# A change to a kernel

A Trainium2 kernel in raw Bass. Each change is traced through the code before it is run; then its result is given, and at the end why.

## The inputs

From the reference program:

~~~python
kernel_name = 'mk_seq_preln_d1_jaxref_r8_41d28f'
_drawn_inputs = setup_inputs
def setup_inputs(seed: int=0):
    np.random.seed(seed)
    _w = jnp.asarray
    def _L0_attn_setup():
        import jax, jax.numpy as jnp
        import numpy as np
        EMBED_DIM = 128
        NUM_HEADS = 8
        NUM_POINTS = 4
        B, N = (4, 1024)
        key = jax.random.key(seed)
        ks = jax.random.split(key, 8)
        C, H, P = (EMBED_DIM, NUM_HEADS, NUM_POINTS)
        sc = 1.0 / np.sqrt(C)
        x = jax.random.normal(ks[0], (B, N, C), dtype=jnp.float32)
        W_off = jax.random.normal(ks[1], (C, H * P * 2), dtype=jnp.float32) * sc
        b_off = jax.random.normal(ks[2], (H * P * 2,), dtype=jnp.float32) * 0.1
        W_attn = jax.random.normal(ks[3], (C, H * P), dtype=jnp.float32) * sc
        b_attn = jax.random.normal(ks[4], (H * P,), dtype=jnp.float32) * 0.1
        W_out = jax.random.normal(ks[5], (C, C), dtype=jnp.float32) * sc
        b_out = jax.random.normal(ks[6], (C,), dtype=jnp.float32) * 0.1
        return {'x': x, 'W_off': W_off, 'b_off': b_off, 'W_attn': W_attn, 'b_attn': b_attn, 'W_out': W_out, 'b_out': b_out}
    _L0_attn_in = _L0_attn_setup()
    def _L0_ffn_setup():
        import jax, jax.numpy as jnp
        import numpy as np
        B, S, D, M, E, K = (2, 256, 128, 176, 8, 2)
        key = jax.random.key(seed)
        k0, k1, k2, k3, k4 = jax.random.split(key, 5)
        scale = 0.02
        return {'x': jax.random.normal(k0, (B, S, D), dtype=jnp.float32), 'w_gate': jax.random.normal(k1, (D, E), dtype=jnp.float32) * scale, 'w_g': jax.random.normal(k2, (E, D, M), dtype=jnp.float32) * scale, 'w_u': jax.random.normal(k3, (E, D, M), dtype=jnp.float32) * scale, 'w_d': jax.random.normal(k4, (E, M, D), dtype=jnp.float32) * scale}
    _L0_ffn_in = _L0_ffn_setup()
    _d = {'L0_attn_x': _L0_attn_in['x'], 'L0_attn_W_off': _L0_attn_in['W_off'], 'L0_attn_b_off': _L0_attn_in['b_off'], 'L0_attn_W_attn': _L0_attn_in['W_attn'], 'L0_attn_b_attn': _L0_attn_in['b_attn'], 'L0_attn_W_out': _L0_attn_in['W_out'], 'L0_attn_b_out': _L0_attn_in['b_out'], 'L0_ffn_w_gate': _L0_ffn_in['w_gate'], 'L0_ffn_w_g': _L0_ffn_in['w_g'], 'L0_ffn_w_u': _L0_ffn_in['w_u'], 'L0_ffn_w_d': _L0_ffn_in['w_d']}
    _x0 = _d['L0_attn_x']
    _d['L0_attn_x'] = jax.random.normal(jax.random.fold_in(jax.random.key(seed), 1), (4, 512, 128), dtype=_x0.dtype)
    del _x0
    return _d
def setup_inputs(seed=0):
    import zlib
    import numpy as np
    out = dict(_drawn_inputs(seed))
    spreads = {}
    factors = {'L0_attn_b_attn': 4.986,
     'L0_attn_b_out': 5.002,
     'L0_ffn_w_gate': 8.0,
     'L0_ffn_w_g': 8.0,
     'L0_ffn_w_u': 8.0,
     'L0_ffn_w_d': 8.0}
    for name, (base, spread) in spreads.items():
        noise = np.random.default_rng([zlib.crc32(name.encode()), seed]).standard_normal(out[name].shape)
        drawn = base * np.exp(spread * noise) if base else spread * noise
        out[name] = jnp.asarray(drawn.astype(out[name].dtype))
    for name, factor in factors.items():
        out[name] = (out[name] * factor).astype(out[name].dtype)
    return out
~~~

## The kernel

This version passes the check below. Parts that the changes do not touch are left out, as marked.

~~~python
import concourse.bass as bass
from concourse import mybir
from contextlib import ExitStack
def deform_attn_then_moe(nc, x, w_off, b_off, w_attn, b_attn, w_out, b_out, w_gate, w_g, w_u, w_d, out):
    fp32, fp32r, bf16, i32 = (mybir.dt.float32, mybir.dt.float32r, mybir.dt.bfloat16, mybir.dt.int32)
    ALU = mybir.AluOpType
    ACT = mybir.ActivationFunctionType
    AX = mybir.AxisListType
    B, N, C = x.shape
    P = 128
    T = N // P
    NE, _, FM = w_g.shape
    HALL = NE * FM
    M = HALL // P
    HP = w_attn.shape[1]
    NP = 4
    NHD = HP // NP
    LO, HI = 16, C // 16
    JL = P // LO
    QL = HP // JL
    PIECES = 3
    GK = 2 * NE
    EPS = 1e-5
    LOWEST = -3.0e38
    LAG = 3
    NH = 3
    NS = 4
# ... lines 28 to 31 left out
    with ctx:
        def sb(name, shape, dt=fp32):
            return ctx.enter_context(nc.sbuf_tensor(name, shape, dt))
        def sem(name):
            return ctx.enter_context(nc.semaphore(name))
# ... lines 37 to 107 left out
        xhi = sb("xhi", [P, 2, N], fp32r)
# ... lines 109 to 130 left out
        def bank(name):
            return ctx.enter_context(nc.psum_tensor(name, [P, 512], fp32))
# ... lines 133 to 139 left out
        st_out, hlo_last = sem("st_out"), sem("hlo_last")
        pool_c, ident_ok, identb_ok, sel_ok, seat_ok, spread_ok, wcat_ok, whi_ok, wlo_ok, cwp_ok, cw_ok, wgt_ok = map(
            sem, ["pool_c", "ident_ok", "identb_ok", "sel_ok", "seat_ok", "spread_ok", "wcat_ok", "whi_ok", "wlo_ok",
                  "cwp_ok", "cw_ok", "wgt_ok"])
        dve, pool = sem("dve"), sem("pool")
        (var_ok, rs_ok, nb_ok, pr_ok, sub_ok, exp_ok, tv_ok, tp_ok, tr_ok, tbd_ok, lo_ok, wt_ok) = map(sem, [
# ... lines 146 to 149 left out
        repp_ok, rep_ok = sem("repp_ok"), sem("rep_ok")
        (varb_ok, rsb_ok, nbb_ok, xn2_ok, xn2p_ok, xhi_ok, xlo_ok, scp_ok, sc_ok, gap_ok, th_ok, g2_ok, gTp_ok,
         gT_ok, y_ok, yp_ok, out_ok) = map(sem, [
             "varb_ok", "rsb_ok", "nbb_ok", "xn2_ok", "xn2p_ok", "xhi_ok", "xlo_ok", "scp_ok", "sc_ok", "gap_ok",
             "th_ok", "g2_ok", "gTp_ok", "gT_ok", "y_ok", "yp_ok", "out_ok"])
        (pg_ok, pu_ok, pw_ok, gw_ok, sg_ok, su_ok, hh_ok, hhi_ok, hlo_ok, dn_ok) = map(sem, [
            "pg_ok", "pu_ok", "pw_ok", "gw_ok", "sg_ok", "su_ok", "hh_ok", "hhi_ok", "hlo_ok", "dn_ok"])
        TURNS = [(0, 1), (1, 2), (2, B)]
        PR_AT = {0: (ps_u[0], 0), 1: (ps_u[1], 0), 2: (ps_y, 0), 3: (ps_y, 256)}
        DIGITS_AT = {b: ps_s for b in range(B)}
        DIGITS_AT[1] = [ps_s[0], ps_s[0]]
        TURN_AT = {b: ps_s[1] for b in range(B)}
        TURN_AT[1] = ps_u[1]
        def turn(b):
            return next(i for i, (b0, b1) in enumerate(TURNS) if b < b1)
        def tiles(b0, b1):
            return slice(b0 * T, b1 * T)
# ... lines 167 to 186 left out
            def link(ins):
                n[0] += 1
                ins.then_inc(pool, 1)
                eng.wait_ge(pool, n[0])
# ... lines 191 to 199 left out
            def rstd(v, m, r, t, ready, count, done):
                eng.wait_ge(ready, count)
                link(eng.tensor_scalar(v[:, t], m[:, t, 1], EPS, None, ALU.add))
                eng.tensor_tensor(r[:, t], v[:, t], mhalf[:, t], ALU.pow).then_inc(done, 1)
            def residual(b):
                t = tiles(b, b + 1)
                if b == 0:
                    eng.wait_ge(ld_bo, 16)
                eng.wait_ge(ld_x[b], 16)
                eng.tensor_tensor(xb[:, t, :], xs[:, t, :], bo[:, :].unsqueeze(1).to_broadcast([P, T, C]),
                                  ALU.add).then_inc(xb_ok, 1)
            def weights_lo(i):
                eng.wait_ge(whi_ok, i + 1)
                eng.tensor_tensor(wlo[:, i, :], raw[:, i, :], whi[:, i, :].bitcast(fp32), ALU.subtract
                                  ).then_inc(wlo_ok, 1)
            def weigh_hi(b):
                eng.wait_ge(eqh_ok, b + 1)
                eng.wait_ge(wt_ok, turn(b) + 1)
                if b >= 1:
                    eng.wait_ge(ss_ok, b)
                eng.tensor_tensor(aw[:, :, :, :], eqh[:, :, :, :],
                                  wt[:, tiles(b, b + 1), :].rearrange("p t (q j) -> p (t q) j", j=JL)
                                  .unsqueeze(2).to_broadcast([P, T * QL, HI, JL]), ALU.mult).then_inc(aw_ok, 1)
# ... lines 223 to 252 left out
        def _(act):
# ... lines 254 to 258 left out
            A = nc.scalar.activation
            def channels(b):
                act.wait_ge(xnp_ok, b + 1)
                A(xnT[:, b, :], ps_g[b % 2][:, :], ACT.Copy).then_inc(xnT_ok, 1)
            def norm1(b):
                act.wait_ge(nb_ok, 1)
                act.wait_ge(xnp_ok, b - 1)
                for t in range(b * T, (b + 1) * T):
                    A(xn[:, t % (2 * T), :], xs[:, t, :], ACT.Identity, bias=nb[:, t:t + 1], scale=rs[:, t:t + 1]
                      ).then_inc(xn_ok, 1)
            def exps(i):
                t = tiles(*TURNS[i])
                act.wait_ge(sub_ok, i + 1)
                A(ex[:, t, :, :], ex[:, t, :, :], ACT.Exp).then_inc(exp_ok, 1)
            def weights_hi(i):
                act.wait_ge(ld_w[i], 16)
                A(whi[:, i, :], raw[:, i, :], ACT.Copy).then_inc(whi_ok, 1)
            def low_T(b):
                act.wait_ge(lop_ok, b + 1)
                if b >= 1:
                    act.wait_ge(repp_ok, QL * b)
                A(loT[:, :], TURN_AT[b][0:HP, 0:256].bitcast(bf16), ACT.Copy).then_inc(loT_ok, 1)
            def digits(b, q0, q1):
                for q in range(q0, q1):
                    act.wait_ge(repp_ok, b * QL + q + 1)
                    if b >= 1 and q == 0:
                        act.wait_ge(oh_ok, b)
                    A(rep[:, q, :], DIGITS_AT[b][q % 2][:, :], ACT.Copy).then_inc(rep_ok, 1)
            def norm2(b, h):
                act.wait_ge(nbb_ok, b)
                act.wait_ge(xn2p_ok, b)
                for t in range(b * T + h * T // 2, b * T + (h + 1) * T // 2):
                    A(xn2[:, t % T, :], x2[:, t, :], ACT.Identity, bias=nbb[:, t:t + 1], scale=rsb[:, t:t + 1]
                      ).then_inc(xn2_ok, 1)
            def x_hi(b):
                act.wait_ge(xn2p_ok, b + 1)
                if b >= 2:
                    act.wait_ge(pu_ok, M * (b - 1))
                A(xhi[:, b % 2, :], ps_s[0][:, :], ACT.Copy).then_inc(xhi_ok, 1)
            def split(b):
                act.wait_ge(gap_ok, b + 1)
                A(th[:, :], gap[:, :], ACT.Tanh, scale=0.5).then_inc(th_ok, 1)
            def gates_T(b):
                act.wait_ge(gTp_ok, b + 1)
                if b >= 2:
                    act.wait_ge(pw_ok, M * (b - 1))
                A(gT[:, b % 2, :], ps_s[1][0:GK, :], ACT.Copy).then_inc(gT_ok, 1)
# ... lines 306 to 324 left out
            def high(j):
                act.wait_ge(hh_ok, j + 1)
                if j >= NS:
                    act.wait_ge(dn_ok, j - NS + 1)
                A(hhi[:, j % NS, :], hh[:, j % NH, :], ACT.Copy).then_inc(hhi_ok, 1)
            def y_out(b):
                act.wait_ge(dn_ok, M * (b + 1))
                if b >= 1:
                    act.wait_ge(yp_ok, b)
                A(ys[:, :], ps_y[:, :], ACT.Copy).then_inc(y_ok, 1)
            def gate(j):
                act.wait_ge(pw_ok, j + 1)
                if j >= 2:
                    act.wait_ge(hh_ok, j - 1)
                A(gw[:, j % 2, :], ps_w[:, :], ACT.Copy).then_inc(gw_ok, 1)
            for b in range(B):
                for m in range(M):
# ... lines 342 to 354 left out
                    if k >= 2:
                        gate(k)
                        high(k - 1)
                    if m == 2 and b >= 1:
                        y_out(b - 1)
                    if b + 1 < B:
                        if m == 0 and b >= 1:
                            digits(b + 1, 2, 4)
                        if m in (5, 5 + 1):
# ... lines 364 to 378 left out
        def _(eng):
            n = [0]
            V = nc.vector
            def did(ins):
                n[0] += 1
                ins.then_inc(dve, 1)
                return n[0]
            def after(step):
                eng.wait_ge(dve, step)
            def link(ins):
                after(did(ins))
            def stats(src, s6, m2, t0, t1):
                for t in range(t0, t1):
                    last = did(V.bn_stats(s6[:, t, :], src[:, t, :]))
                    if t > t0:
                        after(last - 2 if t > t0 + 1 else last - 1)
                        did(V.bn_aggr(m2[:, t - 1, :], s6[:, t - 1, :]))
                after(n[0] - 1)
                return V.bn_aggr(m2[:, t1 - 1, :], s6[:, t1 - 1, :])
            def normalise(dst, src, m2, r, b, done):
                for t in range(b * T, (b + 1) * T):
                    ins = V.tensor_scalar(dst[:, t % dst.shape[1], :], src[:, t, :], m2[:, t, 0:1], r[:, t:t + 1],
                                          ALU.subtract, ALU.mult)
                    ins.then_inc(done, 1)
            def neg_bias(nbias, m2, r, t, ready, count, done):
                eng.wait_ge(ready, count)
                V.scalar_tensor_tensor(out=nbias[:, t], in0=m2[:, t, 0], scalar=-1.0, in1=r[:, t],
                                       op0=ALU.mult, op1=ALU.mult).then_inc(done, 1)
            def norm1(b):
                eng.wait_ge(rs_ok, turn(b) + 1)
                if b >= 2:
                    eng.wait_ge(xnp_ok, b - 1)
                normalise(xn, xs, mv, rs, b, xn_ok)
            def norm2(b):
                eng.wait_ge(rsb_ok, b + 1)
                normalise(xn2, x2, mvb, rsb, b, xn2_ok)
            def project(i):
                b0, b1 = TURNS[i]
                eng.wait_ge(prp_ok, b1)
                u, o = PR_AT[b0]
                nt = (b1 - b0) * T
                V.tensor_tensor(pr[:, tiles(b0, b1), :],
                                u[:, o:o + nt * 2 * HP].rearrange("p (t n) -> p t n", t=nt),
                                bcat[:, :].unsqueeze(1).to_broadcast([P, nt, 2 * HP]), ALU.add).then_inc(pr_ok, 1)
                eng.wait_ge(pr_ok, i + 1)
            step = {}
            def clamp(i):
                t = tiles(*TURNS[i])
                step["cc"] = did(V.tensor_scalar(cc[:, t, :], pr[:, t, 0:HP], C - 1.0, -float(C), ALU.min, ALU.max))
            def magnitude(i):
                t = tiles(*TURNS[i])
                after(step["cc"])
                step["ia"] = did(V.scalar_tensor_tensor(out=ia[:, t, :], in0=cc[:, t, :], scalar=-1.0,
                                                        in1=cc[:, t, :], op0=ALU.mult, op1=ALU.max))
            def to_int(i):
                t = tiles(*TURNS[i])
                after(step["ia"])
                step["ii"] = did(V.tensor_copy(ii[:, t, :], ia[:, t, :]))
                step["ng"] = did(V.tensor_scalar(ng[:, t, :], cc[:, t, :], -1.0, -float(C), ALU.is_le, ALU.mult))
            def rounded_up(i):
                t = tiles(*TURNS[i])
                after(step["ii"])
                step["ig"] = did(V.tensor_tensor(ig[:, t, :], ii[:, t, :], ia[:, t, :], ALU.is_gt))
            def wrap_by(i):
                t = tiles(*TURNS[i])
                after(step["ng"])
                step["fl"] = did(V.tensor_tensor(fl[:, t, :], ii[:, t, :], ng[:, t, :], ALU.add))
            def wrap(i):
                t = tiles(*TURNS[i])
                after(step["fl"])
                step["cc"] = did(V.tensor_tensor(cc[:, t, :], fl[:, t, :], ig[:, t, :], ALU.subtract))
            def index(i):
                t = tiles(*TURNS[i])
                after(step["cc"])
                step["ix"] = did(V.scalar_tensor_tensor(out=ix[:, t, :], in0=cc[:, t, :], scalar=-1.0,
                                                        in1=cc[:, t, :], op0=ALU.mult, op1=ALU.max))
            def high_digit(i):
                t = tiles(*TURNS[i])
                after(step["ix"])
                step["ih"] = did(V.tensor_scalar(ih[:, t, :], ix[:, t, :], 4, None, ALU.arith_shift_right))
            def both_digits(i):
                t = tiles(*TURNS[i])
                after(step["ih"])
                V.scalar_tensor_tensor(out=lo[:, t, :], in0=ih[:, t, :], scalar=-float(LO), in1=ix[:, t, :],
                                       op0=ALU.mult, op1=ALU.add).then_inc(lo_ok, 1)
                V.tensor_copy(hi[:, t, :], ih[:, t, :]).then_inc(hi_ok, 1)
            def logits(t):
                return pr[:, t, HP:2 * HP].rearrange("p t (h q) -> p t h q", q=NP)
            def points_max(i):
                t = tiles(*TURNS[i])
                step["mx"] = did(V.tensor_reduce(mx[:, t, :], logits(t), AX.X, ALU.max))
            def points_sub(i):
                t = tiles(*TURNS[i])
                after(step["mx"])
                nt = t.stop - t.start
                V.tensor_tensor(ex[:, t, :, :], logits(t), mx[:, t, :].unsqueeze(3).to_broadcast([P, nt, NHD, NP]),
                                ALU.subtract).then_inc(sub_ok, 1)
            def points_sum(i):
                t = tiles(*TURNS[i])
                eng.wait_ge(exp_ok, i + 1)
                step["sm"] = did(V.tensor_reduce(sm[:, t, :], ex[:, t, :, :], AX.X, ALU.add))
            def points_inv(i):
                t = tiles(*TURNS[i])
                after(step["sm"])
                step["sm"] = did(V.reciprocal(sm[:, t, :], sm[:, t, :]))
            def points_out(i):
                t = tiles(*TURNS[i])
                after(step["sm"])
                nt = t.stop - t.start
                V.tensor_tensor(wt[:, t, :].rearrange("p t (h q) -> p t h q", q=NP), ex[:, t, :, :],
                                sm[:, t, :].unsqueeze(3).to_broadcast([P, nt, NHD, NP]), ALU.mult
                                ).then_inc(wt_ok, 1)
            def table_in(i):
                b0, b1 = TURNS[i]
                eng.wait_ge(xnT_ok, b1)
                V.tensor_tensor(tv[:, b0:b1, :], own[:, :].unsqueeze(1).to_broadcast([P, b1 - b0, HI]),
                                xnT[:, b0:b1, 0:1].to_broadcast([P, b1 - b0, HI]), ALU.mult).then_inc(tv_ok, 1)
            def table_got(i):
                b0, b1 = TURNS[i]
                eng.wait_ge(tp_ok, i + 1)
                V.tensor_copy(tr[:, b0:b1, 0, :], ps_w[:, b0 * HI:b1 * HI].rearrange("p (b a) -> p b a", a=HI)
                              ).then_inc(tr_ok, 1)
            def table_1(i):
                b0, b1 = TURNS[i]
                eng.wait_ge(tr_ok, i + 1)
                step["t1"] = did(V.tensor_copy(t3[:, b0:b1, 0, :], tr[:, b0:b1, 0, :]))
            def table_rest(i):
                b0, b1 = TURNS[i]
                after(step["t1"])
                step["tr1"] = did(V.tensor_tensor(tr[:, b0:b1, 1, :], tr[:, b0:b1, 0, :], t3[:, b0:b1, 0, :],
                                                  ALU.subtract))
            def table_2(i):
                b0, b1 = TURNS[i]
                after(step["tr1"])
                step["t2"] = did(V.tensor_copy(t3[:, b0:b1, 1, :], tr[:, b0:b1, 1, :]))
            def table_3(i):
                b0, b1 = TURNS[i]
                after(step["t2"])
                step["t3"] = did(V.tensor_tensor(t3[:, b0:b1, 2, :], tr[:, b0:b1, 1, :], t3[:, b0:b1, 1, :],
                                                 ALU.subtract))
            def table_out(i):
                b0, b1 = TURNS[i]
                after(step["t3"])
                k = (b1 - b0) * PIECES
                V.tensor_tensor(tbd[:, b0:b1, :, :, :].rearrange("p b k a j -> p (b k) a j"),
                                own[:, :].unsqueeze(1).unsqueeze(1).to_broadcast([P, k, HI, JL]),
                                t3[:, b0:b1, :, :].rearrange("p b k a -> p (b k) a").unsqueeze(3)
                                .to_broadcast([P, k, HI, JL]), ALU.mult).then_inc(tbd_ok, 1)
            def hi_onehot(b):
                eng.wait_ge(hi_ok, turn(b) + 1)
                if b >= 1:
                    eng.wait_ge(aw_ok, b)
                V.tensor_tensor(eqh[:, :, :, :], row_hi[:, :, :].unsqueeze(1).to_broadcast([P, T * QL, HI, JL]),
                                hi[:, tiles(b, b + 1), :].rearrange("p t (q j) -> p (t q) j", j=JL)
                                .unsqueeze(2).to_broadcast([P, T * QL, HI, JL]), ALU.is_equal).then_inc(eqh_ok, 1)
            def lo_onehot(b):
                eng.wait_ge(rep_ok, QL * (b + 1))
                if b >= 1:
                    eng.wait_ge(look_ok, b * T // 2)
                V.tensor_scalar(oh[:, :, :], rep[:, :, :], col[:, 0:1], None, ALU.is_equal).then_inc(oh_ok, 1)
            def attend(b):
                eng.wait_ge(aw_ok, b + 1)
                w = QL * HI * JL
                for t in range(T):
                    if t % 2 == 0:
                        eng.wait_ge(look_ok, b * T // 2 + t // 2 + 1)
                    ins = V.tensor_tensor_reduce(junk[:, t, :], aw[:, t * QL:(t + 1) * QL, :, :]
                                                 .rearrange("p q a j -> p (q a j)"),
                                                 ps_s[t // 2][:, t % 2 * w:(t % 2 + 1) * w], 1.0, 0.0,
                                                 ALU.mult, ALU.add, ss[:, b * T + t:b * T + t + 1])
                ins.then_inc(ss_ok, 1)
            def add_attention(b):
                eng.wait_ge(ss_ok, b + 1)
                eng.wait_ge(xb_ok, b + 1)
                for u in range(b * T, (b + 1) * T):
                    ins = did(V.scalar_tensor_tensor(out=x2[:, u, :], in0=cw[:, :], scalar=ss[:, u:u + 1],
                                                     in1=xb[:, u, :], op0=ALU.mult, op1=ALU.add))
                step["x2"] = ins
            def stats2(b):
                after(step["x2"])
                stats(x2, st6b, mvb, b * T, (b + 1) * T).then_inc(varb_ok, 1)
            def x_lo(b):
                eng.wait_ge(xhi_ok, b + 1)
                if b >= 2:
                    eng.wait_ge(pu_ok, M * (b - 1))
                V.tensor_tensor(xlo[:, b % 2, :], ps_s[0][:, :], xhi[:, b % 2, :].bitcast(fp32), ALU.subtract
                                ).then_inc(xlo_ok, 1)
            def wide(v):
                return v.unsqueeze(2).to_broadcast([P, T, NE])
# ... lines 568 to 586 left out
            def chosen(b):
                did(V.tensor_tensor(both[:, :, :], key[:, :, :], wide(tkey[:, :, 1]), ALU.is_ge))
                link(V.tensor_tensor(one1[:, :, :], key[:, :, :], wide(tkey[:, :, 0]), ALU.is_ge))
                step["sign"] = did(V.scalar_tensor_tensor(out=sign[:, :, :], in0=one1[:, :, :], scalar=2.0,
                                                          in1=both[:, :, :], op0=ALU.mult, op1=ALU.subtract))
            def gates(b):
                eng.wait_ge(th_ok, b + 1)
                after(step["sign"])
                link(V.tensor_tensor(gs[:, :, :], sign[:, :, :], wide(th[:, :]), ALU.mult))
                link(V.tensor_tensor(gs[:, :, :], gs[:, :, :], both[:, :, :], ALU.add))
                if b >= 1:
                    eng.wait_ge(gTp_ok, b)
                link(V.tensor_scalar(g2[:, :, 0, :], gs[:, :, :], 0.5, None, ALU.mult))
                V.scalar_tensor_tensor(out=g2[:, :, 1, :], in0=gs[:, :, :], scalar=0.5,
                                       in1=g2[:, :, 0, :].bitcast(fp32), op0=ALU.mult, op1=ALU.subtract
                                       ).then_inc(g2_ok, 1)
            def stats1(b):
                eng.wait_ge(ld_x[b], 16)
                return stats(xs, st6, mv, b * T, (b + 1) * T)
# ... lines 606 to 672 left out
            wrap_by(1)
            V.tensor_copy(wgt2[:, 0, :], wgt[:, :]).then_inc(wgt_ok, 1)
            wrap(1)
            table_got(1)
            index(1)
            eng.wait_ge(wgt_ok, 1)
            V.tensor_tensor(wgt2[:, 1, :], wgt[:, :], wgt2[:, 0, :].bitcast(fp32), ALU.subtract).then_inc(wgt_ok, 1)
            table_in(2)
            high_digit(1)
# ... lines 682 to 699 left out
            def emit(b):
                t = tiles(b, b + 1)
                eng.wait_ge(yp_ok, b + 1)
                V.tensor_tensor(x2[:, t, :], ps_s[0][:, :].rearrange("p (t c) -> p t c", t=T), x2[:, t, :], ALU.add
                                ).then_inc(out_ok, 1)
            def up(k):
                eng.wait_ge(sg_ok, k + 1)
                eng.wait_ge(pu_ok, k + 1)
                V.tensor_tensor(su[:, k % NH, :], sg[:, k % 2, :], ps_u[k % 2][:, :], ALU.mult).then_inc(su_ok, 1)
            def gated(k):
                eng.wait_ge(su_ok, k + 1)
                eng.wait_ge(gw_ok, k + 1)
                if k >= NH:
                    eng.wait_ge(hlo_ok, k - NH + 1)
                V.tensor_tensor(hh[:, k % NH, :], su[:, k % NH, :], gw[:, k % 2, :], ALU.mult).then_inc(hh_ok, 1)
            for b in range(B):
                for m in range(M):
                    k = b * M + m
                    if k >= 3:
                        gated(k - 1)
                    up(k)
                    if k == 0:
                        gates(0)
                        V.tensor_scalar(spread[:, :].rearrange("k (e m) -> k e m", e=NE),
                                        row_n[0:GK, 0:NE].unsqueeze(2).to_broadcast([GK, NE, FM]), col[0:GK, 1:2], None,
                                        ALU.is_equal).then_inc(spread_ok, 1)
                    if k == 1:
                        lo_onehot(1)
                        clamp(2)
                    if k == 2:
                        gated(0)
                        gated(1)
                    if b == 0:
                        if m == 1:
                            table_1(2)
                            magnitude(2)
                            table_rest(2)
                            to_int(2)
                        if m == 2:
                            rounded_up(2)
                            wrap_by(2)
                            table_2(2)
                        if m == 3:
                            wrap(2)
                            table_3(2)
                        if m == 4:
                            index(2)
                            points_sum(2)
                        if m == 5:
                            high_digit(2)
                            points_inv(2)
                        if m == 6:
                            both_digits(2)
                            points_out(2)
                        if m == 7:
                            table_out(2)
                    if b + 1 < B:
                        if m == (2 if b == 0 else 2):
                            attend(b + 1)
                        if m == (3 if b == 0 else 3):
                            add_attention(b + 1)
                        if m == 3:
                            stats2(b + 1)
                        if m == 4:
                            neg_bias(nbb, mvb, rsb, tiles(b + 1, b + 2), rsb_ok, b + 2, nbb_ok)
                        if m == 7:
                            x_lo(b + 1)
                        if m == 8:
                            best(b + 1)
                            chosen(b + 1)
                        if m == 9:
                            gates(b + 1)
                    if m == 4 and b >= 1:
                        emit(b - 1)
                    if 1 <= b < B - 1 and m == 1:
                        lo_onehot(b + 1)
                    if b + 2 < B:
                        if m == 9:
                            hi_onehot(b + 2)
            k = B * M - 1
            gated(k)
            eng.wait_ge(hhi_ok, k + 1)
            eng.wait_ge(dn_ok, k - NS + 1)
            V.tensor_tensor(hlo[:, k % NS, :], hh[:, k % NH, :], hhi[:, k % NS, :].bitcast(fp32), ALU.subtract
                            ).then_inc(hlo_last, 1)
            emit(B - 1)
        @block.tensor
        def _(pe):
            def mm(o, l, r, start=True, stop=True):
                return nc.tensor.matmul(o, l, r, start=start, stop=stop)
            def channels(b):
                if b >= 2:
                    pe.wait_ge(xnT_ok, b - 1)
                for t in range(T):
                    pe.wait_ge(xn_ok, b * T + t + 1)
                    last = nc.tensor.transpose(ps_g[b % 2][:, t * P:(t + 1) * P], xn[:, b % 2 * T + t, :], ident[:, :])
                last.then_inc(xnp_ok, 1)
            def project(b):
                pe.wait_ge(xnT_ok, b + 1)
                u, o = PR_AT[b]
                if b == 2:
                    pe.wait_ge(cw_ok, 1)
                for t in range(T):
                    last = mm(u[:, o + t * 2 * HP:o + (t + 1) * 2 * HP], xnT[:, b, t * P:(t + 1) * P],
                              wcat[:, :])
                last.then_inc(prp_ok, 1)
            def table(i):
                b0, b1 = TURNS[i]
                pe.wait_ge(tv_ok, i + 1)
                if i >= 1:
                    pe.wait_ge(tr_ok, i)
                mm(ps_w[:, b0 * HI:b1 * HI], sel_lo[:, :],
                   tv[:, b0:b1, :].rearrange("p b a -> p (b a)")).then_inc(tp_ok, 1)
            def turn_lo(b):
                pe.wait_ge(lo_ok, turn(b) + 1)
                if b == 1:
                    pe.wait_ge(pr_ok, 2)
                if b >= 2:
                    pe.wait_ge(ss_ok, b)
                for t in range(T):
                    last = nc.tensor.transpose(TURN_AT[b][0:HP, t * 64:(t + 1) * 64].bitcast(bf16),
                                               lo[:, b * T + t, :], identb[:, :])
                last.then_inc(lop_ok, 1)
            def replicate(b, q0, q1):
                for q in range(q0, q1):
                    if q == 0:
                        pe.wait_ge(loT_ok, b + 1)
                        if b >= 1:
                            pe.wait_ge(xlo_ok, b)
                    if b >= 2 and q == 1:
                        pe.wait_ge(sc_ok, b)
                    if b == 1 and q >= 1:
                        pe.wait_ge(rep_ok, QL + q)
                    elif b >= 2 and q == 3:
                        pe.wait_ge(gT_ok, b)
                    elif q >= 2:
                        pe.wait_ge(rep_ok, b * QL + q - 1)
                    mm(DIGITS_AT[b][q % 2][:, :], seat[:, q * JL:(q + 1) * JL, :].rearrange("k c b -> k (c b)"), loT[:, :]
                       ).then_inc(repp_ok, 1)
            def look(b):
                pe.wait_ge(oh_ok, b + 1)
                pe.wait_ge(tbd_ok, turn(b) + 1)
                if b == 1:
                    pe.wait_ge(gT_ok, 1)
                w = HI * JL
                for t in range(T):
                    for q in range(QL):
                        at = (t % 2) * QL * w + q * w
                        for i in range(PIECES):
                            last = mm(ps_s[t // 2][:, at:at + w], oh[:, q, t * P:(t + 1) * P],
                                      tbd[:, b, i, :, :].rearrange("p a j -> p (a j)"),
                                      start=(i == 0), stop=(i == PIECES - 1))
                    if t % 2 == 1:
                        last.then_inc(look_ok, 1)
            def turn_x(b):
                if b == 0:
                    pe.wait_ge(ss_ok, 1)
                if b >= 2:
                    pe.wait_ge(out_ok, b - 1)
                for t in range(T):
                    pe.wait_ge(xn2_ok, b * T + t + 1)
                    last = nc.tensor.transpose(ps_s[0][:, t * P:(t + 1) * P], xn2[:, t, :], ident[:, :])
                last.then_inc(xn2p_ok, 1)
            def scores(b):
                pe.wait_ge(xhi_ok, b + 1)
                pe.wait_ge(xlo_ok, b + 1)
                if 1 <= b < B - 1:
                    pe.wait_ge(loT_ok, b + 2)
                w2 = wgt2[:, :, :].rearrange("p k e -> p (k e)")
                for t in range(T):
                    at = slice(t * 2 * NE, (t + 1) * 2 * NE)
                    mm(ps_s[1][:, at], xhi[:, b % 2, t * P:(t + 1) * P], w2, start=True, stop=False)
                    last = mm(ps_s[1][:, at], xlo[:, b % 2, t * P:(t + 1) * P], w2, start=False, stop=True)
                last.then_inc(scp_ok, 1)
            def turn_g(b):
                pe.wait_ge(g2_ok, b + 1)
                if 1 <= b < B - 1:
                    pe.wait_ge(rep_ok, (b + 1) * QL + 2)
                for t in range(T):
                    last = nc.tensor.transpose(ps_s[1][0:GK, t * P:(t + 1) * P],
                                               g2[:, t, :, :].rearrange("p k e -> p (k e)").bitcast(fp32),
                                               ident[:, :])
                last.then_inc(gTp_ok, 1)
            def turn_y(b):
                pe.wait_ge(y_ok, b + 1)
                if b + 2 < B:
                    pe.wait_ge(ss_ok, b + 3)
                if b == B - 1:
                    pe.wait_ge(out_ok, b)
                for t in range(T):
                    last = nc.tensor.transpose(ps_s[0][:, t * P:(t + 1) * P], ys[:, t * P:(t + 1) * P], ident[:, :])
                last.then_inc(yp_ok, 1)
            pe.wait_ge(ident_ok, 1)
            channels(0)
            pe.wait_ge(wcat_ok, 2)
            project(0)
            pe.wait_ge(sel_ok, 1)
            table(0)
            channels(1)
            pe.wait_ge(pool_c, 5)
            pe.wait_ge(ld_wo, 16)
            mm(ps_y[:, 0:C], ones[:, :], wo[:, :]).then_inc(cwp_ok, 1)
            project(1)
            pe.wait_ge(identb_ok, 1)
            turn_lo(0)
            pe.wait_ge(seat_ok, 1)
            replicate(0, 0, QL)
            look(0)
            channels(2)
            table(1)
            channels(3)
            project(2)
            project(3)
            turn_x(0)
            table(2)
            turn_lo(1)
            pe.wait_ge(wgt_ok, 2)
            scores(0)
            def down(j):
                c = j % M
                pe.wait_ge(hhi_ok, j + 1)
                if c == 0 and j > 0:
                    pe.wait_ge(y_ok, j // M)
                wh, wl = (w[:, 2, c * P:(c + 1) * P] for w in (whi, wlo))
                mm(ps_y[:, :], wh, hhi[:, j % NS, :], start=(c == 0), stop=False)
                mm(ps_y[:, :], wl, hhi[:, j % NS, :], start=False, stop=False)
                if j == B * M - 1:
                    pe.wait_ge(hlo_last, 1)
                else:
                    pe.wait_ge(hlo_ok, j + 1)
                mm(ps_y[:, :], wh, hlo[:, j % NS, :], start=False, stop=(c == M - 1)).then_inc(dn_ok, 1)
            def gate(k):
                if k == 0:
                    pe.wait_ge(spread_ok, 1)
                    pe.wait_ge(tr_ok, len(TURNS))
                else:
                    pe.wait_ge(gw_ok, k)
                pe.wait_ge(gT_ok, k // M + 1)
                m = k % M
                mm(ps_w[:, :], spread[:, m * P:(m + 1) * P], gT[:, k // M % 2, :]).then_inc(pw_ok, 1)
            for b in range(B):
                for m in range(M):
                    k = b * M + m
                    xh, xl = xhi[:, b % 2, :], xlo[:, b % 2, :]
                    cols = slice(m * P, (m + 1) * P)
                    for i, (ps, ok, free) in enumerate([(ps_g, pg_ok, sg_ok), (ps_u, pu_ok, su_ok)]):
                        if k >= 2:
                            pe.wait_ge(free, k - 1)
                        elif k == 0:
                            pe.wait_ge(wlo_ok, i + 1)
                        if i == 1 and k < 2:
                            pe.wait_ge(loT_ok, 2)
                        mm(ps[k % 2][:, :], whi[:, i, cols], xh, start=True, stop=False)
                        mm(ps[k % 2][:, :], wlo[:, i, cols], xh, start=False, stop=False)
                        mm(ps[k % 2][:, :], whi[:, i, cols], xl, start=False, stop=True).then_inc(ok, 1)
                        if k < 2:
                            replicate(1, 2 * k + i, 2 * k + i + 1)
                        if k == 2 and i == 0:
                            gate(0)
                    if k == 1:
                        turn_g(0)
                    if k == 2:
                        gate(1)
                    if k >= 3:
                        gate(k)
                    if k == LAG:
                        pe.wait_ge(wlo_ok, 3)
                        pe.wait_ge(pr_ok, 3)
                    if k >= LAG:
                        down(k - LAG)
                    if m == 3 and b >= 1:
                        turn_y(b - 1)
                    if b + 1 < B:
                        if m == 0 and b >= 1:
                            replicate(b + 1, 2, 4)
                        if m == 2:
                            look(b + 1)
                            if k == 2:
                                gate(2)
                        if m == 7:
                            turn_x(b + 1)
                        if m == 8:
                            scores(b + 1)
                        if m == 10:
                            turn_g(b + 1)
                    if b + 2 < B:
                        if m == 7:
                            turn_lo(b + 2)
                        if m == 9:
                            replicate(b + 2, 0, 2)
            for j in range(B * M - LAG, B * M):
                down(j)
            turn_y(B - 1)
_INS = ['L0_attn_x', 'L0_attn_W_off', 'L0_attn_b_off', 'L0_attn_W_attn', 'L0_attn_b_attn', 'L0_attn_W_out',
        'L0_attn_b_out', 'L0_ffn_w_gate', 'L0_ffn_w_g', 'L0_ffn_w_u', 'L0_ffn_w_d']
def kernel(**inputs):
    import numpy as _np
    import concourse.bacc as _bacc
    from concourse import mybir as _mybir
    from concourse.bass_utils import run_bass_kernel_spmd as _run
    nc = _bacc.Bacc("TRN2", target_bir_lowering=False, num_devices=1)
    arrays, args = {}, []
    for name in _INS:
        a = _np.ascontiguousarray(inputs[name])
        arrays[f"in_{name}_dram"] = a
        args.append(nc.dram_tensor(f"in_{name}_dram", a.shape, _mybir.dt.from_np(a.dtype), kind="ExternalInput").ap())
    shape = arrays[f"in_{_INS[0]}_dram"].shape
    args.append(nc.dram_tensor("out_0_dram", shape, _mybir.dt.float32, kind="ExternalOutput").ap())
    deform_attn_then_moe(nc, *args)
    r = _run(nc, [arrays], core_ids=[0])
    return r.results[0]["out_0_dram"]
~~~

## The check

Each version is built for the chip and then run in the instruction-level simulator with its race detector on. The run must end, and the outputs must be finite and agree with the reference within bounds. A version can fail by a data race, a semaphore race, a deadlock, NaN or inf, wrong values, a read of memory that it has not written, or a refusal by the build. The simulator fills memory that was never written with NaN and refuses most reads of bytes that still belong to an earlier tile.

## Change 1, to the kernel above

~~~diff
--- before.py
+++ after.py
@@ -913,8 +913,6 @@
             turn_x(0)
             table(2)
             turn_lo(1)
-            pe.wait_ge(wgt_ok, 2)
-            scores(0)
             def down(j):
                 c = j % M
                 pe.wait_ge(hhi_ok, j + 1)
@@ -952,6 +950,9 @@
                         mm(ps[k % 2][:, :], whi[:, i, cols], xh, start=True, stop=False)
                         mm(ps[k % 2][:, :], wlo[:, i, cols], xh, start=False, stop=False)
                         mm(ps[k % 2][:, :], whi[:, i, cols], xl, start=False, stop=True).then_inc(ok, 1)
+                        if k == 0 and i == 1:
+                            pe.wait_ge(wgt_ok, 2)
+                            scores(0)
                         if k < 2:
                             replicate(1, 2 * k + i, 2 * k + i + 1)
                         if k == 2 and i == 0:
~~~

### Trace

1. The diff has two hunks.
 - Hunk 1 removes `pe.wait_ge(wgt_ok, 2)` and `scores(0)` from the PE prologue. This touches ps_s[1], xhi slot 0, xlo slot 0 and wgt2, and semaphores wgt_ok, xhi_ok, xlo_ok and scp_ok.
 - Hunk 2 puts the same two statements into the PE loop at k = 0, i = 1, after the third matmul into ps_u[0] and before `replicate(1, 1, 2)`.

2. Constants: C = 128, so HI = 8. LO = 16, JL = 8, HP = 32, QL = 4, T = 4, HALL = 8*176 = 1408, M = 11, B = 4.

3. PSUM at the new place. `scores(0)` writes ps_s[1] columns 0 to 63. Could the digits of batch 1 now meet it there? `DIGITS_AT[1] = [ps_s[0], ps_s[0]]`, so `replicate(1, 0, 1)` writes ps_s[0], and `TURN_AT[1]` is ps_u[1]. Nothing newly issued ahead of the scores touches ps_s[1]. The next PE writer of ps_s[1] is `turn_g(0)` at k = 1, which waits `g2_ok` 1. That bank is not disturbed.

4. ps_s[0]: `replicate(1, 0, 1)` overwrites the transposed xn2 after `xlo_ok` 1. The reader x_lo(0) has finished by then, and x_lo(0) itself waited for `xhi_ok` 1, so ACT has read it too. The scores take SBUF operands, so this bank is closed.

5. Could the move make a cycle? `scores(0)` now sits behind wlo_ok 1, wlo_ok 2, loT_ok 2 and xlo_ok 1. `low_T(1)` waits lop_ok 2 and repp_ok 4, both given by the PE prologue. `split(0)` waits gap_ok 1, from the DVE work behind the scores; if ACT issued it before `low_T(1)`, PE and ACT would block. The ACT prologue is left out, so a cycle is neither shown nor excluded. ps_g[0] and ps_u[0] need no free wait at k = 0.

6. The removed block carried waits. At the head of `scores(0)` stand `pe.wait_ge(xhi_ok, b + 1)` and `pe.wait_ge(xlo_ok, b + 1)`, that is 1 and 1, and `wgt_ok` 2 stood before them. Which later PE instructions leaned on them?
 - wgt2 is read only by the scores, and its wait moved along.
 - xhi slot 0 is read by the loop as `xh`, and xlo slot 0 as `xl`.

7. First trip, k = 0, i = 0. The tuple is (ps_g, pg_ok, sg_ok). `k >= 2` is false, so the only wait is `pe.wait_ge(wlo_ok, 1)`. Then:
 - `mm(ps[0], whi[:, 0, cols], xh)` reads xhi[:, 0, :].
 - The second matmul reads it again.
 - The third reads xlo[:, 0, :].
 Only afterwards does `replicate(1, 0, 1)` wait loT_ok 2 and xlo_ok 1. All three reads precede every direct wait on xhi_ok or xlo_ok.

8. Who writes these bytes? ACT writes xhi in `x_hi(0)`: `act.wait_ge(xn2p_ok, 1)`, then the Copy with xhi_ok. DVE writes xlo in `x_lo(0)` after `xhi_ok` 1. Both start only after `turn_x(0)` on PE completes, and that is issued three calls before the loop. Program order on PE places the transposes ahead of the matmuls but says nothing of ACT or DVE having finished their copies. The Trainium skill (the architecture page) states that engines run in parallel and synchronise only through semaphores.

9. Does another wait imply it indirectly?
 - wlo_ok 1 comes from Pool's `weights_lo(0)` after whi_ok 1, which comes from `weights_hi(0)` after ld_w[0]. That chain contains no x_lo. It would cover xhi only if ACT issued `x_hi(0)` earlier than `weights_hi(0)`; those lines are left out.
 - `table(2)` waits tv_ok 3, from `table_in(2)`, whose printed place is before `high_digit(1)`.
 - `turn_lo(1)` waits lo_ok 2, from `both_digits(1)`, and pr_ok 2. Had DVE issued `x_lo(0)` ahead of `both_digits(1)`, lo_ok 2 might cover both tiles. DVE lines 682 to 699 are left out; nothing printed supplies such an order, and `both_digits(1)` needs only step["ih"] from the `high_digit(1)` just printed.
 No printed line closes the hazard.

10. k = 0, i = 1 onward: `replicate(1, 0, 1)` waited xlo_ok 1, so the later reads of slot 0 in batch 0 are ordered. At k = 11, `scores(1)` at m = 8 of the previous batch has already waited xhi_ok 2 and xlo_ok 2; at k = 22, scores(2) did so with 3; at k = 33, scores(3) did so with 4. Only the first trip is exposed.

11. Weighing. The reads of xhi and xlo in the k = 0, i = 0 matmuls lack the ordering that the early `scores(0)` gave. The same fault could surface as a read of unwritten xhi bytes, but the unordered access pair is the root and would be expected to be reported by the race detector. The possible cycle in step 5 rests on unseen lines and ranks below. The forecast is a data race on xhi or xlo slot 0.

Verdict before the run: it fails with a data race (chance of passing: 9 in 100).

### Result

The version failed with a data race.

~~~text
RaceCondition: Single-core race (core 0)
WRITE(xhi) without proper synchronization with prior op READ(xhi) which is PE instruction #102, but this WRITE is only synchronized with PE instructions through #95.
Prior Instruction I-1788 :  PE Matmult out=[dt.float32@ps_g0_set:[[512, 128], [1, 512]]] in=[dt.float32r@xhi_set:[[1024, 128], [1, 512]], dt.float32r@wlo_set:[[4224, 128], [1, 128]]] start_tensor_calc=False stop_tensor_calc=False tile_size=(128, 128) tile_position=(0, 0) 
Current Instruction I-315 : ACT Activation wait:S[xn2p_ok]>=1 out=[dt.float32r@xhi_set:[[1024, 128], [1, 512]]] in=[dt.float32@ps_s0_set:[[512, 128], [1, 512]], 0, 1, 0] func=ActivationFunctionType.Copy  update:S[xhi_ok]++1
~~~

## Trying a fix

Step 7 found it: PE #102, with `wlo` into ps_g0, is its second matmul; ACT I-315, `x_hi(0)`, is synchronized only through PE #95. The repair must supply xhi_ok 1 and xlo_ok 1 before the first loop matmul, leaving the scores at their new place.

~~~diff
--- before.py
+++ after.py
@@ -946,4 +946,7 @@
                         elif k == 0:
                             pe.wait_ge(wlo_ok, i + 1)
+                            if i == 0:
+                                pe.wait_ge(xhi_ok, 1)
+                                pe.wait_ge(xlo_ok, 1)
                         if i == 1 and k < 2:
                             pe.wait_ge(loT_ok, 2)
~~~

Both operands are complete before the first loop matmul, as the early `scores(0)` had ensured. These two waits stood on PE before any loop matmul in the passing version, so they alone add no cycle. What remains is the moved block: `scores(0)` now follows the waits for loT_ok 2 and wlo_ok 2. If ACT, DVE or Pool reaches either only after work on the scores, a deadlock hidden so far appears. That order is not printed; a pass is likelier. Chance of passing: 72 in 100.

The patched version passed the check.

The run confirms that waiting for both tiles ahead of the first matmul ends the race, and that the feared deadlock is absent; the patched version was not run on a chip. The fault is cured with more order than needed: the first two matmuls read no xlo, yet wait for it. The wait for `xlo_ok` 1 is needed only before the third matmul, not before the first as the try says. The moved `scores(0)` stays, and no other place needs mending.

## Why change 1 failed

The rule is in the Trainium skill's architecture page: engines run independently and only semaphores order them. Before the change, the waits on `xhi_ok` and `xlo_ok` at the head of `scores(0)` also protected the first loop matmuls. A chip could read stale xhi or xlo bytes and put wrong values into the gate product, so harm is possible there (not run).

The trace in hindsight. The forecast was right, and steps 7 to 9 decided it. Step 9 left two indirect chains open on unseen lines; the message closes both, because the read came before the write that they would have had to order ahead of it. It does not name xlo, but `x_lo(0)` waits for `xhi_ok` 1 and no wait stands between the second and third matmul, so the xlo read was just as exposed. Step 5 left a possible cycle open on the unseen ACT prologue. The patched version keeps `scores(0)` in the loop and passes, so in that version no such cycle exists.

To carry over. When a block that contains semaphore waits is moved later on an engine's queue, list every instruction now ahead of it that reads or writes the buffers those waits guarded, and check that another wait, direct or through a chain, covers each.
